# A change to a kernel

A Trainium2 kernel in raw Bass for eight cores. Each change is traced through the code before it is run; then its result is given, and at the end why.

## The inputs

The reference program's inputs, by name, type and shape, before any split over the cores:

~~~text
L0_attn_x: float32 [8, 2048, 1024]
L0_attn_Wq: float32 [1024, 1024]
L0_attn_Wk: float32 [1024, 1024]
L0_attn_Wv: float32 [1024, 1024]
L0_attn_Wo: float32 [1024, 1024]
L0_ffn_ln_gamma: float32 [1024]
L0_ffn_ln_beta: float32 [1024]
L0_ffn_fc1_q: int32 [1024, 4096]
L0_ffn_fc1_scales: float32 [8, 4096]
L0_ffn_fc1_bias: float32 [4096]
L0_ffn_fc2_q: int32 [4096, 1024]
L0_ffn_fc2_scales: float32 [32, 1024]
L0_ffn_fc2_bias: float32 [1024]
~~~

## The kernel

This version passes the check below. Parts that the changes do not touch are left out, as marked.

~~~python
import numpy as np
from contextlib import ExitStack
import concourse.bass as bass
import concourse.mybir as mybir
from concourse.bass_utils import run_bass_kernel_spmd
F32 = mybir.dt.float32
BF16 = mybir.dt.bfloat16
I32 = mybir.dt.int32
AF = mybir.ActivationFunctionType
ALU = mybir.AluOpType
P = 128
T = 2048
# ... lines 13 to 17 left out
NU = 32
NSUB = 16
# ... lines 20 to 32 left out
PO_O = [10312, 12104]
PD_O = [13896, 16384]
WQ_O = 0
WK_O = 2048
WV_O = 4096
SG_O = 6144
# ... lines 39 to 44 stand in the diff
SE_O = 14336
W1_O = [0, 3584]
# ... lines 47 to 57 left out
CHUNKS = [("q", 0, 0), ("k", 0, 0), ("v", 0, 0), ("v", 0, 1)]
# ... lines 59 to 65 left out
def cast_slots():
# ... lines 67 to 71 left out
            out[s + 1] += [CI["v", p // 2, 0], CI["v", p // 2, 1]]
    for j in range(8):
# ... lines 74 to 85 stand in the diff
def z_tile(k):
    return k % 8, 1 - k // 8
# ... lines 88 to 90 left out
def build_nc():
    nc = bass.Bass("TRN2", target_bir_lowering=False)
    def dram(nm, shape, dt=F32, kind="ExternalInput"):
        return nc.dram_tensor(nm, shape, dt, kind=kind).ap()
    x_in = dram("x_in", [T, D])
    xt = dram("xt", [D, T])
    wq = dram("wq", [NP, P, 1024])
# ... lines 98 to 105 stand in the diff
    lnb = dram("lnb", [P, 8])
    identf = dram("identf", [P, P])
    maskw = dram("maskw", [P, 512], BF16)
    outt = dram("outt", [D, T], kind="ExternalOutput")
    st_sc = dram("st_sc", [3, T], kind="Internal")
    o_sc = dram("o_sc", [NP, NTB, P, 1024], BF16, kind="Internal")
    w1_sc = dram("w1_sc", [2 * NSUB, P, 3584], BF16, kind="Internal")
    w2_sc = dram("w2_sc", [2 * NSUB, P, 2048], BF16, kind="Internal")
# ... lines 114 to 117 left out
    sbuf = lambda nm, shape, dt=F32: es.enter_context(nc.sbuf_tensor(nm, shape, dt))
    sem = lambda nm: es.enter_context(nc.semaphore(nm))
    with es:
        RX = sbuf("RX", [P, 16384])
        RH = sbuf("RH", [P, 16384])
        RW = sbuf("RW", [P, RW_N])
# ... lines 124 to 127 left out
        gs = sbuf("gs", [P, 8])
        bs = sbuf("bs", [P, 8])
        BN = sbuf("BN", [P, 12])
        MV = sbuf("MV", [P, 32])
        AV = sbuf("AV", [P, 32])
# ... lines 133 to 137 left out
        XB = RX[:].bitcast(BF16)
        HB = RH[:].bitcast(BF16)
        WB = RW[:].bitcast(BF16)
        HI = RH[:].bitcast(I32)
        WI = RW[:].bitcast(I32)
        def rh(o, n):
            return RH[:, o:o + n]
        def rw(o, n):
            return RW[:, o:o + n]
# ... lines 147 to 150 left out
        def hi_t(R, tb, kt, o=0, n=512):
            a = tb * 8192 + kt * 1024 + o
            return R[:, a:a + n]
        def lo_t(R, tb, kt, o=0, n=512):
            a = tb * 8192 + kt * 1024 + 512 + o
            return R[:, a:a + n]
        def split_at(ci):
            kind, i, c = CHUNKS[ci]
            if kind == "q":
                h = 2 * (WQ_O + 1024 * (i % 2))
            elif kind == "k":
                h = 2 * (WK_O + 1024 * (i % 2))
            elif kind == "o":
                h = 2 * (WO_O + 1024 * i)
            else:
# ... lines 166 to 175 stand in the diff
        def zt(H, nt, blk):
            t = 8 * (1 - blk) + nt
# ... lines 178 to 193 left out
        xnl = [sem("xnl%d" % i) for i in range(16)]
# ... lines 195 to 200 left out
        st2 = sem("st2")
        hrw = sem("hrw")
# ... lines 203 to 214 stand in the diff
        ad = sem("ad")
        ktd = sem("ktd")
# ... lines 217 to 235 left out
        wev = sem("wev")
        sst = [sem("sst%d" % i) for i in range(2)]
# ... lines 238 to 243 stand in the diff
        htm = sem("htm")
        hhi = sem("hhi")
        hlo = sem("hlo")
        hos = sem("hos")
        hrd = [sem("hrd%d" % i) for i in range(7)]
        w1l = [sem("w1l%d" % i) for i in range(2)]
# ... lines 250 to 256 left out
        zd = sem("zd")
# ... lines 258 to 273 left out
        def _(sync):
            def load_x_rows(b):
                for tt in range(4):
                    if b >= 2:
                        sync.wait_ge(thd, 8 * (b - 1))
                    r = 4 * b + tt
                    sync.dma_start(out=rt(b, tt), in_=x_in[r * P:(r + 1) * P, :]
                                   ).then_inc(xnl[r], 16)
            def load_chunk(ci):
                kind, i, c = CHUNKS[ci]
                if ci >= 2:
                    sync.wait_ge(wlo, ci - 1)
                src = {"q": wq, "k": wk, "v": wv, "o": wo}[kind]
# ... lines 287 to 309 stand in the diff
            load_chunk(1)
            sync.dma_start(out=mask[:], in_=maskw).then_inc(ldc, 16)
            load_x_rows(1)
            sync.dma_start(out=gs[:], in_=lng).then_inc(ldc, 16)
            sync.dma_start(out=bs[:], in_=lnb).then_inc(ldc, 16)
            sync.dma_start(out=b1s[:], in_=b1).then_inc(ldc, 16)
# ... lines 316 to 336 stand in the diff
                                   in_=HB[:, 2 * OS_O + 1024 * (u % 2):
                                          2 * OS_O + 1024 * (u % 2) + 1024]
                                   ).then_inc(ost[u % 2], 16)
                if p == 7:
                    sync.wait_ge(kd, 28 + b + 1)
                    sync.wait_ge(ost[b % 2], 16 * ((24 + b) // 2 + 1))
                    sync.dma_start(
                        out=XB[:, b * 8192:b * 8192 + 7 * 1024]
# ... lines 345 to 357 stand in the diff
                        sync.wait_ge(hmu, 4)
                    for j in range(3):
                        sync.dma_start(
                            out=rw(XR_O + 1024 * j, 1024),
                            in_=st_sc[j:j + 1, 1024 * H:1024 * H + 1024]
                            .partition_broadcast(P)).then_inc(hrl, 16)
                if n == 0:
                    sync.wait_ge(kd, NU)
                elif n == 1:
                    sync.wait_ge(vd, 64)
                    sync.wait_ge(wlo, NCH)
                else:
                    sync.wait_ge(hlo, n - 1)
# ... lines 371 to 375 left out
                sync.dma_start(out=rw(d, 3072).rearrange("r (j w) -> r j w", j=2)[:, :, 0:512],
                               in_=src[:, :, t + 512:t + 1024]).then_inc(hxl[n % 2], 16)
            def keep_2x(n):
                H, k = divmod(n, 4)
# ... lines 380 to 385 stand in the diff
            for n in range(8):
                if n + 1 < 8:
                    keep_2x(n + 1)
                if n >= 4:
                    sync.wait_ge(hlo, n + 1)
# ... lines 391 to 402 stand in the diff
                sync.dma_start(out=XB[:, o:o + 4096].rearrange("r (c w) -> r c w", c=2),
                               in_=w2_sc[i:i + 2].rearrange("c r w -> r c w")
                               ).then_inc(w2l[g % 2], 16)
# ... lines 406 to 412 left out
            def load_fp(f):
# ... lines 414 to 418 left out
                sync.dma_start(out=rh(FX_O + 512, 512), in_=s_sc[nt, blk]).then_inc(fpl, 16)
            def keep_fp(f):
                nt, blk = z_tile(f)
                sync.wait_ge(fpo, f + 1)
                sync.dma_start(out=outt[nt * P:nt * P + P, TB * blk:TB * blk + TB],
                               in_=rh(FX_O, 512)).then_inc(fps, 16)
            def load_last(e):
                nt, blk = z_tile(e)
                sync.dma_start(out=fx(e, 0),
# ... lines 428 to 440 stand in the diff
            for g in range(NST):
                H, i = divmod(g, NSUB)
# ... lines 443 to 454 stand in the diff
                        sync.wait_ge(ypd, 7 * g + m + 1)
                        o = 512 * PR[m][1]
                        for lo in range(2):
                            sync.dma_start(
                                out=HB[:, 0:4 * 7168].rearrange("r (k w) -> r k w", k=4)[
# ... lines 460 to 465 stand in the diff
                if g == NST - 3:
# ... lines 467 to 473 left out
            sync.wait_ge(ypd, 7 * NST)
# ... lines 475 to 487 left out
        def _(gpsimd):
            def split_lo(ci):
                h, l = split_at(ci)
# ... lines 491 to 512 stand in the diff
                gpsimd.wait_ge(hrl, 48 * (n // 4 + 1))
                a = rw(d + 512, 1024).rearrange("r (j t) -> r j t", j=2)
                b = rw(d, 3072).rearrange("r (j w) -> r j w", j=2)[:, :, 0:512]
                for j, t in ((0, a), (1, b)):
                    m = rw(XR_O + 512 * j, 512).unsqueeze(1).broadcast_to([P, 2, TB])
                    gpsimd.tensor_tensor(t, t, m, ALU.subtract).then_inc(hsb, 1)
            def h_op(n, lo):
                R, o = (HB, 7168 * n) if n < 4 else (XB, 0)
# ... lines 521 to 538 stand in the diff
                        for k in range(3):
# ... lines 540 to 553 stand in the diff
                gpsimd.wait_ge(yhi, 4 * g + q + 1)
                gpsimd.tensor_tensor(WB[:, y + 512:y + 1024], rw(YT_O + 512 * q, 512),
                                     WB[:, y:y + 512], ALU.subtract).then_inc(yop, 1)
            for g in range(NST):
                y_lo(g, 0)
                for f in fin_step(g):
# ... lines 560 to 564 left out
                    gpsimd.drain()
# ... lines 566 to 569 left out
            for e in list(range(12)) + [12, 14]:
# ... lines 571 to 573 left out
                gpsimd.tensor_tensor(z, z, fx(e, 0), ALU.add).then_inc(oev, 1)
        @block.vector
        def _(vector):
            def newton(y, a, t, out):
                vector.tensor_tensor(t, y, y, ALU.mult)
                vector.drain()
                vector.tensor_tensor(t, t, a, ALU.mult)
                vector.drain()
                vector.tensor_scalar(t, t, -0.5, 1.5, ALU.mult, ALU.add)
# ... lines 583 to 598 stand in the diff
                vector.drain()
                vector.scalar_tensor_tensor(a[:, 4:8].unsqueeze(2), a[:, 0:4].unsqueeze(2),
                                            EPS_LN, mv[:, :, 1:2], ALU.mult, ALU.add)
# ... lines 602 to 607 stand in the diff
                vector.tensor_copy(SR[:, 32 + 4 * b:36 + 4 * b], NW[:, 8 * b + 4:8 * b + 8])
                vector.drain()
                vector.engine_nop().then_inc(rst, 1)
                for tt in range(4):
                    i = 4 * b + tt
                    xn = rt(b, tt)
# ... lines 614 to 631 stand in the diff
            def max_q(u):
# ... lines 633 to 635 left out
                vector.scalar_tensor_tensor(
                    rh(QB_O + 512 * (u % 2), 512), rh(TQ_O, 512), EPS_PHI, bank(0),
                    ALU.add, ALU.max).then_inc(qev, 1)
            def min_k(u):
                vector.wait_ge(kd, u + 1)
                vector.tensor_scalar_min(rh(TK_O, 512), bank(1), CLIP).then_inc(kmn, 1)
            def max_k(u):
# ... lines 643 to 645 left out
                vector.scalar_tensor_tensor(
                    rh(KB_O + 512 * (u % 2), 512), rh(TK_O, 512), EPS_PHI, bank(1),
                    ALU.add, ALU.max).then_inc(kev, 1)
            def masks(u):
                if u >= 1:
                    vector.wait_ge(cd, 2 * u)
                for i in range(2):
                    vector.wait_ge(ad, 2 * u + i + 1)
                    vector.tensor_tensor(rh(AM_O + 512 * i, 512), bank(3 + i), mask[:],
                                         ALU.mult).then_inc(aev, 1)
            def states(u):
                b = u % 4
                for c in range(4):
# ... lines 659 to 673 left out
                    vector.drain()
                vector.engine_nop().then_inc(sev, 1)
            def divide(u):
# ... lines 677 to 685 left out
                vector.drain()
                for i in range(2):
                    g = bank(6 + i, 0, 260).rearrange("r (g e) -> r g e", e=65)
                    inst = vector.tensor_tensor(
# ... lines 690 to 694 left out
                    if i == 1:
                        inst.then_inc(nev, 1)
# ... lines 697 to 702 left out
            def o_lo(u):
                h, l = o_parts(u)
                vector.wait_ge(ohi, u + 1)
                vector.tensor_tensor(l, bank(5), h, ALU.subtract).then_inc(olo, 1)
            def h_unit(n):
# ... lines 708 to 711 left out
                for j, t in ((0, a), (1, b)):
                    vector.wait_ge(hsb, 2 * n + j + 1)
                    m = rw(XR_O + 1024 + 512 * j, 512).unsqueeze(1).broadcast_to([P, 2, TB])
                    inst = vector.scalar_tensor_tensor(
                        rw(d + 2048 + 1024 * j, 1024).rearrange("r (j t) -> r j t", j=2),
                        t, 2.0, m, ALU.mult, ALU.mult)
                    if j == 1:
                        inst.then_inc(h2x, 1)
                vector.drain()
                for j, t in ((0, a), (1, b)):
                    m = rw(XR_O + 2048 + 512 * j, 512).unsqueeze(1).broadcast_to([P, 2, TB])
                    inst = vector.tensor_tensor(t, t, m, ALU.mult)
                    if j == 1:
                        inst.then_inc(hmu, 1)
                vector.drain()
# ... lines 727 to 735 stand in the diff
                vector.tensor_tensor(rw(d + 3072, 512), rw(d + 1536, 512), rw(d, 512),
                                     ALU.subtract)
                vector.drain()
                vector.tensor_tensor(rw(d + 2560, 512), rw(d + 1536, 512), rw(d + 2048, 512),
                                     ALU.subtract)
                vector.drain()
                vector.tensor_tensor(rw(d + 3584, 512), rw(d + 1024, 512), rw(d + 2560, 512),
                                     ALU.subtract).then_inc(htm, 1)
# ... lines 744 to 749 left out
            max_q(0)
# ... lines 751 to 777 stand in the diff
                H = s // NSUB
# ... lines 779 to 782 left out
                vector.wait_ge(zd, zi + 1)
# ... lines 784 to 788 left out
                else:
                    vector.wait_ge(zev, zi - 15)
                    vector.tensor_tensor(z, src, z, ALU.add).then_inc(zev, 1)
# ... lines 792 to 809 left out
            def add_2x(H, k):
                nt, blk = z_tile(k)
                vector.wait_ge(zxl, 16 * (16 * H + k + 1))
                vector.drain()
                vector.tensor_tensor(zt(H, nt, blk), zt(H, nt, blk), rh(XB_O, 512), ALU.add
                                     ).then_inc(zxa, 1)
                vector.drain()
            def g_mul(e):
# ... lines 818 to 821 left out
                vector.tensor_tensor(z, z, fx(e, 512), ALU.mult).then_inc(gmu, 1)
                if e in (13, 15):
                    vector.wait_ge(gmu, e + 1)
                    vector.tensor_tensor(z, z, fx(e, 0), ALU.add).then_inc(oed, 1)
# ... lines 826 to 842 left out
        def _(scalar):
# ... lines 844 to 849 stand in the diff
                    scalar.wait_ge(kd, 4 * (i - 1))
                if kind == "v" and i >= 1:
                    scalar.wait_ge(vd, 16 * i)
# ... lines 853 to 855 left out
            def root(b):
                scalar.wait_ge(lst, b + 1)
                scalar.activation(LT[:, 8:16], AV[:, 8 * b:8 * b + 8], AF.Ln)
                scalar.drain()
                scalar.activation(LT[:, 0:8], LT[:, 8:16], AF.Exp, scale=-0.5
                                  ).then_inc(lse, 1)
            def x_hi(b):
# ... lines 863 to 877 stand in the diff
                scalar.drain()
                scalar.activation(rh(at, 512), rh(at, 512), AF.Ln, bias=1.0
                                  ).then_inc(landed, 1)
            def v_out(v, tt):
                g, b = divmod(v, 4)
                scalar.wait_ge(vd, 4 * v + tt + 1)
# ... lines 884 to 888 left out
            def k_rows(u):
# ... lines 890 to 892 left out
                scalar.copy(rh(KN_O, 512), bank(5)).then_inc(kne, 1)
            def o_hi(u):
# ... lines 895 to 898 left out
                else:
# ... lines 900 to 902 left out
                    h = HB[:, o:o + 512]
                scalar.copy(h, bank(5)).then_inc(ohi, 1)
# ... lines 905 to 911 stand in the diff
            def s_keep(i):
                tb, jt = divmod(i, 8)
# ... lines 914 to 921 stand in the diff
                    scalar.wait_ge(qev, NU)
                    scalar.wait_ge(kev, NU)
# ... lines 924 to 936 stand in the diff
            x_hi(0)
            root(1)
# ... lines 939 to 941 left out
            soft(kmn, 0, TK_O, 0, kln)
# ... lines 943 to 948 stand in the diff
                v = 4 * (nu // 8) + nu % 4
# ... lines 950 to 952 left out
                if nv:
# ... lines 954 to 967 stand in the diff
                    soft(kmn, 0, TK_O, nu, kln)
                if u == NU - 1:
                    wo_out(0)
# ... lines 971 to 981 stand in the diff
                if g >= 1:
                    scalar.wait_ge(yad, 7 * (g - 1) + 2)
                scalar.copy(rw(U1_O, 512), bank(ybank(g, 0))).then_inc(ycp, 1)
            def y_silu(g, q):
# ... lines 986 to 990 left out
                scalar.activation(t, t, AF.Silu, bias=b1s[:, f:f + 1]).then_inc(ysl, 1)
                scalar.wait_ge(ysl, 4 * g + q + 1)
                if g >= 2 and q == 0:
                    scalar.wait_ge(zd, 16 * (g - 1))
                scalar.copy(WB[:, y:y + 512], t).then_inc(yhi, 1)
            for g in range(NST):
                copy_p(g)
                y_silu(g, 0)
                for f in fin_step(g):
# ... lines 1000 to 1002 left out
                    scalar.wait_ge(zev, 16 * NSUB)
# ... lines 1004 to 1006 left out
            for e in range(16):
                nt, blk = z_tile(e)
                z = zt(1, nt, blk)
                scalar.wait_ge(zev, 16 * (NST - 1) + e + 1)
# ... lines 1011 to 1014 left out
        def _(tensor):
# ... lines 1016 to 1019 left out
            def proj_q(u, half):
# ... lines 1021 to 1027 left out
                for kt in range(4 * half, 4 * half + 4):
                    inst = mm3(bank(0), WB[:, w + 128 * kt:w + 128 * kt + 128],
# ... lines 1030 to 1032 left out
                if half == 1:
                    inst.then_inc(qd, 1)
            def proj_k(u, half):
# ... lines 1036 to 1042 left out
                for kt in range(4 * half, 4 * half + 4):
                    inst = mm3(bank(1), WB[:, w + 128 * kt:w + 128 * kt + 128],
# ... lines 1045 to 1049 left out
            def proj_v(v, tt):
# ... lines 1051 to 1056 left out
                for kt in range(8):
                    inst = mm3(bank(2, 0, 256), hi_t(XB, b, kt, 128 * tt, 128),
# ... lines 1059 to 1063 left out
            def scores(u):
# ... lines 1065 to 1070 left out
                for c in range(4):
                    for h in range(2):
                        r0, r1 = 64 * h, 64 * h + 64
                        inst = tensor.matmul(
# ... lines 1075 to 1080 left out
                for c in range(4):
                    inst = tensor.transpose(bank(5, 128 * c, 128), rh(k + 128 * c, 128), ident[:])
                inst.then_inc(ktd, 1)
            def state_steps(u):
# ... lines 1085 to 1090 left out
                for c in range(4):
                    if not (b == 3 and c == 3):
                        inst = tensor.matmul(
# ... lines 1094 to 1099 left out
            def outputs(u):
# ... lines 1101 to 1104 left out
                for c in range(4):
                    first = b == 0 and c == 0
                    for h in range(2):
                        inst = tensor.matmul(
# ... lines 1109 to 1111 left out
                    for h in range(2):
                        r0, r1 = 64 * h, 64 * h + 64
                        if not first:
                            inst = tensor.matmul(
# ... lines 1116 to 1121 left out
            def turn(u):
                tensor.wait_ge(nev, u + 1)
                for c in range(4):
                    inst = tensor.transpose(bank(5, 128 * c, 128), rw(NM_O + 128 * c, 128),
                                            ident[:])
                inst.then_inc(dd, 1)
            def wo_mm(i, half):
# ... lines 1129 to 1144 left out
                for kt in range(4 * half, 4 * half + 4):
                    inst = mm3(bank(i % 4), WB[:, w + 128 * kt:w + 128 * kt + 128],
# ... lines 1147 to 1151 left out
            def turn_x(b):
                tensor.wait_ge(hrw, 4 * b + 4)
                for kt in range(8):
                    if 8 * b + kt >= 2:
                        tensor.wait_ge(xlo, 8 * b + kt - 1)
                    for tt in range(4):
                        inst = tensor.transpose(
# ... lines 1159 to 1207 left out
            def y_half(g, r):
# ... lines 1209 to 1224 left out
                for k in range(2 * (r % 2), 2 * (r % 2) + 2):
# ... lines 1226 to 1229 left out
                    inst = mm3(bank(ybank(g, m)), WB[:, a:a + 128],
# ... lines 1231 to 1233 left out
                if r % 2 == 1:
                    inst.then_inc(ypd, 1)
            def z_mm(s, k):
# ... lines 1237 to 1245 left out
                for i in range(2):
                    a = 2 * W2_O[s % 2] + 2048 * i + 128 * nt
                    y = 2 * YO_O[s % 2] + 1024 * (2 * i + blk)
                    inst = mm3(bank(3 + zi % 5), XB[:, a:a + 128], XB[:, a + 1024:a + 1024 + 128],
                               WB[:, y:y + 512], WB[:, y + 512:y + 1024],
                               start=(i == 0), stop=(i == 1))
                inst.then_inc(zd, 1)
# ... lines 1253 to 1267 left out
def _w1_parts(a, rows):
    a = a.reshape(2, 2, 2, rows, NSUB, 2, P)
# ... lines 1270 to 1278 stand in the diff
    f32 = lambda a: np.ascontiguousarray(np.asarray(a, dtype=np.float32))
    i32 = lambda a: np.ascontiguousarray(np.asarray(a, dtype=np.int32))
    x = f32(L0_attn_x)
    def by_rows(w, n):
        w = f32(w).reshape(D // n, n, 8, P)
        return np.ascontiguousarray(w.transpose(0, 3, 2, 1).reshape(D // n, P, 8 * n))
    common = {
        "wq": by_rows(L0_attn_Wq, P), "wk": by_rows(L0_attn_Wk, P),
# ... lines 1287 to 1293 stand in the diff
        "lnb": np.ascontiguousarray(f32(L0_ffn_ln_beta).reshape(8, P).T),
        "identf": np.eye(P, dtype=np.float32),
# ... lines 1296 to 1304 left out
~~~

## The check

Each version is built for the chip and then run in the instruction-level simulator with its race detector on. The run must end, and the outputs must be finite and agree with the reference within bounds. A version can fail by a data race, a semaphore race, a deadlock, NaN or inf, wrong values, a read of memory that it has not written, or a refusal by the build. The simulator fills memory that was never written with NaN and refuses most reads of bytes that still belong to an earlier tile.

## Change 1, to the kernel above

~~~diff
--- before.py
+++ after.py
@@ -39,6 +39,8 @@
 WO_O = 8192
 NM_O = 18432
 RT_O = [8192, 12288]
+PO2_O = [8192, 9984]
+PD2_O = [12288, 14336]
 RW_N = 19456
 XD_O = [0, 4096]
 XR_O = 16384
@@ -74,12 +76,15 @@
         out[26 + j // 2].append(CI["o", j, 0])
     return out
 SPLIT = cast_slots()
-def prep_slots():
-    out = {u: [2 * u + 2, 2 * u + 3] for u in range(-1, NU - 1)}
-    out[NU - 1] = []
-    return out
-PREP = prep_slots()
-NPREP = 4 * NSUB
+NPAIR = 2 * NSUB
+def prep_at(k):
+    if k % 2 == 0 or k == 1:
+        return 0
+    return 1 if k < 28 else 2
+def po_at(k):
+    return 1 if k % 2 == 1 and 3 <= k < 26 else 0
+def same_place(at, k):
+    return max([j for j in range(k) if at(j) == at(k)], default=None)
 NST = 2 * NSUB
 def fin_step(g):
     return [2 * (g - 18), 2 * (g - 18) + 1] if 18 <= g < 26 else []
@@ -98,8 +103,8 @@
     wk = dram("wk", [NP, P, 1024])
     wv = dram("wv", [4, P, 2048])
     wo = dram("wo", [8, P, 1024])
-    fq = dram("fq", [NPREP, P, 1024], I32)
-    fs = dram("fs", [NPREP, 1024])
+    fq = dram("fq", [2, NPAIR, P, 1024], I32)
+    fs = dram("fs", [2, NPAIR, 1024])
     b1 = dram("b1", [P, 32])
     b2 = dram("b2", [P, 8])
     lng = dram("lng", [P, 8])
@@ -166,10 +171,26 @@
                 h = 2 * WV_O + 1024 * c
                 return h, h + 2048
             return h, h + 1024
-        def pd(hu, o, n):
-            return rh(PD_O[0] + o, n) if hu % 2 == 0 else rw(PD_O[1] + o, n)
-        def po(hu, o, n):
-            a = 2 * PO_O[hu % 2] + o
+        def pd(k, kind, o, n):
+            at = prep_at(k)
+            if at == 2:
+                if kind == 0:
+                    return rw(WV_O + o, n)
+                return rw(WQ_O + o, n) if o < 1024 else rw(WK_O + o - 1024, n)
+            if at == 1:
+                return rw(PD2_O[kind] + o, n)
+            return rw(PD_O[1] + o, n) if kind else rh(PD_O[0] + o, n)
+        def pint(k, kind):
+            at = prep_at(k)
+            if at == 0 and kind == 0:
+                return HI[:, PD_O[0]:PD_O[0] + 1024]
+            o = [PD_O, PD2_O, [WV_O, WQ_O]][at][kind]
+            return WI[:, o:o + 1024]
+        def po(k, kind, o, n):
+            if po_at(k):
+                a = 2 * PO2_O[kind] + o
+                return WB[:, a:a + n]
+            a = 2 * PO_O[kind] + o
             return HB[:, a:a + n]
         def rt(b, tt):
             return rw(RT_O[b % 2] + 1024 * tt, 1024)
@@ -203,12 +224,12 @@
         thd = sem("thd")
         xhi = sem("xhi")
         xlo = sem("xlo")
-        pql = [sem("pql%d" % i) for i in range(2)]
-        pdq = sem("pdq")
+        pql = [[sem("pql%d%d" % (i, j)) for j in range(2)] for i in range(2)]
+        pdq = [sem("pdq%d" % i) for i in range(2)]
         psm = sem("psm")
-        phi = sem("phi")
-        plo = sem("plo")
-        pst = [sem("pst%d" % i) for i in range(2)]
+        phi = [sem("phi%d" % i) for i in range(2)]
+        plo = [sem("plo%d" % i) for i in range(2)]
+        pst = [[sem("pst%d%d" % (i, j)) for j in range(2)] for i in range(2)]
         qd = sem("qd")
         kd = sem("kd")
         vd = sem("vd")
@@ -238,6 +259,8 @@
         hrl = sem("hrl")
         hxl = [sem("hxl%d" % i) for i in range(2)]
         hsb = sem("hsb")
+        hxr = sem("hxr")
+        hxh = sem("hxh")
         h2x = sem("h2x")
         h2s = sem("h2s")
         hmu = sem("hmu")
@@ -287,23 +310,28 @@
                 sync.dma_start(out=rw(SG_O + 1024 * (ci % 2), 1024),
                                in_=src[i][:, 1024 * c:1024 * c + 1024]
                                ).then_inc(wsl[ci % 2], 16)
-            def load_prep(hu):
-                if hu >= 2:
-                    sync.wait_ge(plo, hu - 1)
-                I = [HI, WI][hu % 2]
-                o = PD_O[hu % 2]
-                sync.dma_start(out=I[:, o:o + 1024], in_=fq[hu]).then_inc(pql[hu % 2], 16)
-                sync.dma_start(out=pd(hu, 1024, 1024),
-                               in_=fs[hu:hu + 1, :].partition_broadcast(P)
-                               ).then_inc(pql[hu % 2], 16)
-            def keep_prep(hu):
-                sync.wait_ge(plo, hu + 1)
-                if hu % 2 == 0:
-                    sync.dma_start(out=w1_sc[hu // 2], in_=po(hu, 0, 3584)
-                                   ).then_inc(pst[0], 16)
-                else:
-                    sync.dma_start(out=w2_sc[hu // 2], in_=po(hu, 0, 2048)
-                                   ).then_inc(pst[1], 16)
+            def load_prep(k):
+                j = same_place(prep_at, k)
+                if k == 3:
+                    sync.wait_ge(thd, 32)
+                if k == 29:
+                    sync.wait_ge(vd, 64)
+                    sync.wait_ge(qd, 28)
+                    sync.wait_ge(kd, 28)
+                for kind in range(2):
+                    if j is not None:
+                        sync.wait_ge(plo[kind], j + 1)
+                    sync.dma_start(out=pint(k, kind), in_=fq[kind, k]
+                                   ).then_inc(pql[kind][k % 2], 16)
+                    sync.dma_start(out=pd(k, kind, 1024, 1024),
+                                   in_=fs[kind, k:k + 1, :].partition_broadcast(P)
+                                   ).then_inc(pql[kind][k % 2], 16)
+            def keep_prep(k):
+                for kind in range(2):
+                    sync.wait_ge(plo[kind], k + 1)
+                    dst, n = [(w1_sc, 3584), (w2_sc, 2048)][kind]
+                    sync.dma_start(out=dst[k], in_=po(k, kind, 0, n)
+                                   ).then_inc(pst[kind][k % 2], 16)
             load_x_rows(0)
             sync.dma_start(out=ident[:], in_=identf).then_inc(ldc, 16)
             load_chunk(0)
@@ -316,21 +344,21 @@
             sync.dma_start(out=b2s[:], in_=b2).then_inc(ldc, 16)
             load_chunk(2)
             load_chunk(3)
-            for hu in PREP[-1]:
-                load_prep(hu)
             load_x_rows(2)
+            load_prep(0)
             load_x_rows(3)
             for u in range(NU):
                 p, b = divmod(u, 4)
+                if u + 1 < NPAIR:
+                    load_prep(u + 1)
+                if u >= 1:
+                    keep_prep(u - 1)
                 if u == 0:
                     for ci in SPLIT[1]:
                         load_chunk(ci)
                 if 1 <= u < NU - 1:
                     for ci in SPLIT[u + 1]:
                         load_chunk(ci)
-                for hu in PREP[u]:
-                    load_prep(hu)
-                    keep_prep(hu - 2)
                 if u < 28:
                     sync.wait_ge(olo, u + 1)
                     sync.dma_start(out=o_sc[p, b],
@@ -345,13 +373,13 @@
                         .rearrange("r (p w) -> r p w", p=7),
                         in_=o_sc[0:7, b].rearrange("p r w -> r p w")
                     ).then_inc(orl[b], 16)
-            keep_prep(NPREP - 2)
-            keep_prep(NPREP - 1)
+            keep_prep(NPAIR - 1)
             def load_h(n):
                 H, k = divmod(n, 4)
                 if k == 0:
                     if H == 0:
-                        sync.wait_ge(plo, NPREP)
+                        for kind in range(2):
+                            sync.wait_ge(plo[kind], NPAIR)
                         sync.wait_ge(dd, NU)
                         sync.wait_ge(st2, 48)
                     else:
@@ -380,6 +408,12 @@
                 sync.wait_ge(h2x, n + 1)
                 sync.dma_start(out=r_sc[H, k], in_=rw(XD_O[n % 2] + 2048, 2048)
                                ).then_inc(h2s, 16)
+            def load_w1(g):
+                o = 2 * W1_O[g % 2]
+                i = 2 * (g % NSUB)
+                sync.dma_start(out=WB[:, o:o + 7168].rearrange("r (c w) -> r c w", c=2),
+                               in_=w1_sc[i:i + 2].rearrange("c r w -> r c w")
+                               ).then_inc(w1l[g % 2], 16)
             load_h(0)
             load_h(1)
             keep_2x(0)
@@ -391,12 +425,10 @@
                     sync.dma_start(out=h_sc[n - 4], in_=XB[:, 0:7168]).then_inc(hos, 16)
                 if n + 2 < 8:
                     load_h(n + 2)
-            def load_w1(g):
-                o = 2 * W1_O[g % 2]
-                i = 2 * (g % NSUB)
-                sync.dma_start(out=WB[:, o:o + 7168].rearrange("r (c w) -> r c w", c=2),
-                               in_=w1_sc[i:i + 2].rearrange("c r w -> r c w")
-                               ).then_inc(w1l[g % 2], 16)
+                if n >= 6:
+                    for j in range(2):
+                        sync.wait_ge(pst[0][j], 16 * (NPAIR // 2))
+                    load_w1(n - 6)
             def load_w2(g):
                 o = 2 * W2_O[g % 2]
                 i = 2 * (g % NSUB)
@@ -428,13 +460,9 @@
                                in_=xt[nt * P:nt * P + P, 1024 + TB * blk:1024 + TB * blk + TB]
                                ).then_inc(fxl[e], 16)
                 sync.dma_start(out=fx(e, 512), in_=s_sc[nt, 2 + blk]).then_inc(fxl[e], 16)
-            for i in range(2):
-                sync.wait_ge(pst[i], 16 * (NPREP // 2))
-                sync.wait_ge(sst[i], 16 * 16)
-            sync.wait_ge(hlo, 8)
+            for j in range(2):
+                sync.wait_ge(pst[1][j], 16 * (NPAIR // 2))
             sync.wait_ge(h2s, 16 * 8)
-            load_w1(0)
-            load_w1(1)
             sync.wait_ge(wod, 32)
             load_w2(0)
             load_w2(1)
@@ -443,12 +471,12 @@
                 if 4 <= i < 12:
                     load_2x(H, 2 * (i - 4))
                     load_2x(H, 2 * (i - 4) + 1)
+                if g == NSUB:
+                    for j in range(2):
+                        sync.wait_ge(sst[j], 16 * 16)
                 for f in fin_step(g):
                     load_fp(f)
                     keep_fp(f)
-                if 1 <= g < NST - 1:
-                    sync.wait_ge(zd, 16 * g)
-                    load_w2(g + 1)
                 if g == NSUB - 1:
                     sync.wait_ge(hos, 16 * 4)
                     for m in range(7):
@@ -460,6 +488,9 @@
                                     :, :, o + 3584 * lo:o + 3584 * lo + 512],
                                 in_=h_sc[:, :, o + 3584 * lo:o + 3584 * lo + 512]
                                 .rearrange("k r w -> r k w")).then_inc(hrd[m], 16)
+                if 1 <= g < NST - 1:
+                    sync.wait_ge(zd, 16 * g)
+                    load_w2(g + 1)
                 if g + 2 < NST:
                     sync.wait_ge(ypd, 7 * (g + 1))
                     load_w1(g + 2)
@@ -491,22 +522,21 @@
                 gpsimd.wait_ge(whi, ci + 1)
                 gpsimd.tensor_tensor(WB[:, l:l + 1024], rw(SG_O + 1024 * (ci % 2), 1024),
                                      WB[:, h:h + 1024], ALU.subtract).then_inc(wlo, 1)
-            def p_sums(hu):
-                gpsimd.wait_ge(pdq, hu + 1)
-                gpsimd.tensor_tensor(pd(hu, 1024, 256), pd(hu, 0, 256), pd(hu, 768, 256), ALU.add)
-                gpsimd.tensor_tensor(pd(hu, 1536, 256), pd(hu, 256, 256), pd(hu, 0, 256),
-                                     ALU.subtract)
+            def p_sums(k):
+                a = lambda o: pd(k, 0, o, 256)
+                gpsimd.wait_ge(pdq[0], k + 1)
+                gpsimd.tensor_tensor(a(1024), a(0), a(768), ALU.add)
+                gpsimd.tensor_tensor(a(1536), a(256), a(0), ALU.subtract)
                 gpsimd.drain()
-                gpsimd.tensor_tensor(pd(hu, 1280, 256), pd(hu, 1024, 256), pd(hu, 256, 256),
-                                     ALU.subtract)
+                gpsimd.tensor_tensor(a(1280), a(1024), a(256), ALU.subtract)
                 gpsimd.drain()
-                gpsimd.tensor_tensor(pd(hu, 1792, 256), pd(hu, 512, 256), pd(hu, 1280, 256),
-                                     ALU.subtract).then_inc(psm, 1)
-            def p_lo(hu):
-                gpsimd.wait_ge(phi, hu + 1)
-                o, n = [(256, 1792), (0, 1024)][hu % 2]
-                gpsimd.tensor_tensor(po(hu, n, n), pd(hu, o, n), po(hu, 0, n),
-                                     ALU.subtract).then_inc(plo, 1)
+                gpsimd.tensor_tensor(a(1792), a(512), a(1280), ALU.subtract).then_inc(psm, 1)
+            def p_lo(k):
+                for kind in range(2):
+                    gpsimd.wait_ge(phi[kind], k + 1)
+                    o, n = [(256, 1792), (0, 1024)][kind]
+                    gpsimd.tensor_tensor(po(k, kind, n, n), pd(k, kind, o, n), po(k, kind, 0, n),
+                                         ALU.subtract).then_inc(plo[kind], 1)
             def h_sub(n):
                 d = XD_O[n % 2]
                 gpsimd.wait_ge(hxl[n % 2], 32 * (n // 2 + 1))
@@ -521,18 +551,16 @@
                 return R[:, o + 3584 * lo:o + 3584 * lo + 3584]
             def h_lo(n):
                 gpsimd.wait_ge(hhi, n + 1)
-                gpsimd.tensor_tensor(h_op(n, 1), rw(XD_O[n % 2] + 512, 3584), h_op(n, 0),
-                                     ALU.subtract).then_inc(hlo, 1)
+                gpsimd.tensor_tensor(h_op(n, 1)[:, 1536:3584], rw(XD_O[n % 2] + 2048, 2048),
+                                     h_op(n, 0)[:, 1536:3584], ALU.subtract).then_inc(hlo, 1)
             for ci in range(4):
                 split_lo(ci)
-            p_sums(0)
             for u in range(NU):
+                if u >= 1:
+                    p_lo(u - 1)
                 for ci in SPLIT[u]:
                     split_lo(ci)
-                for hu in PREP[u - 1]:
-                    p_lo(hu)
-                for hu in PREP[u][0:1]:
-                    p_sums(hu)
+                p_sums(u)
                 if u == 3:
                     gpsimd.wait_ge(rst, 4)
                     with nc.allow_non_contiguous_dma(reason="token statistics to rows"):
@@ -540,14 +568,13 @@
                             gpsimd.dma_start(
                                 out=st_sc[k].rearrange("(i r) -> r i", r=P),
                                 in_=SR[:, 16 * k:16 * k + 16]).then_inc(st2, 16)
+            p_lo(NU - 1)
             h_sub(0)
             h_sub(1)
-            for n in range(0, 8, 2):
+            for n in range(8):
                 h_lo(n)
-                h_lo(n + 1)
                 if n + 2 < 8:
                     h_sub(n + 2)
-                    h_sub(n + 3)
             def y_lo(g, q):
                 i, blk = YQ[q]
                 y = 2 * YO_O[g % 2] + 1024 * (2 * i + blk)
@@ -583,16 +610,16 @@
                 vector.drain()
                 vector.tensor_tensor(out, t, y, ALU.mult)
                 vector.drain()
-            def row_stats(b):
-                for tt in range(4):
-                    i = 4 * b + tt
-                    vector.wait_ge(xnl[i], 16)
-                    xn = rt(b, tt)
-                    vector.bn_stats(BN[:, 0:6], xn[:, 0:512])
-                    vector.bn_stats(BN[:, 6:12], xn[:, 512:1024])
-                    vector.drain()
-                    vector.bn_aggr(MV[:, 2 * i:2 * i + 2], BN[:])
-                    vector.drain()
+            def row_sums(b, tt):
+                i = 4 * b + tt
+                vector.wait_ge(xnl[i], 16)
+                xn = rt(b, tt)
+                vector.bn_stats(BN[:, 0:6], xn[:, 0:512])
+                vector.bn_stats(BN[:, 6:12], xn[:, 512:1024])
+                vector.drain()
+                vector.bn_aggr(MV[:, 2 * i:2 * i + 2], BN[:])
+                vector.drain()
+            def row_vars(b):
                 mv = MV[:, 8 * b:8 * b + 8].rearrange("r (i k) -> r i k", k=2)
                 a = AV[:, 8 * b:8 * b + 8]
                 vector.tensor_scalar_add(a[:, 0:4].unsqueeze(2), mv[:, :, 1:2], EPS_LN)
@@ -602,6 +629,8 @@
                 vector.tensor_copy(SR[:, 4 * b:4 * b + 4].unsqueeze(2), mv[:, :, 0:1])
                 vector.drain()
                 vector.engine_nop().then_inc(lst, 1)
+            def row_norm(b):
+                a = AV[:, 8 * b:8 * b + 8]
                 vector.wait_ge(lse, b + 1)
                 newton(LT[:, 0:8], a, LT[:, 16:24], NW[:, 8 * b:8 * b + 8])
                 vector.tensor_copy(SR[:, 16 + 4 * b:20 + 4 * b], NW[:, 8 * b:8 * b + 4])
@@ -614,18 +643,21 @@
                     vector.tensor_scalar(xn, xn, MV[:, 2 * i:2 * i + 1],
                                          NW[:, 8 * b + tt:8 * b + 1 + tt],
                                          ALU.subtract, ALU.mult).then_inc(hrw, 1)
+            def row_stats(b):
+                for tt in range(4):
+                    row_sums(b, tt)
+                row_vars(b)
+                row_norm(b)
             def x_lo(b):
                 for kt in range(8):
                     vector.wait_ge(xhi, 8 * b + kt + 1)
                     vector.tensor_tensor(lo_t(XB, b, kt), bank(6 + kt % 2), hi_t(XB, b, kt),
                                          ALU.subtract).then_inc(xlo, 1)
-            def p_dequant(hu):
-                vector.wait_ge(pql[hu % 2], 32 * (hu // 2 + 1))
-                I = [HI, WI][hu % 2]
-                o = PD_O[hu % 2]
-                vector.scalar_tensor_tensor(pd(hu, 0, 1024), I[:, o:o + 1024], -128.0,
-                                            pd(hu, 1024, 1024), ALU.add, ALU.mult
-                                            ).then_inc(pdq, 1)
+            def p_dequant(k, kind):
+                vector.wait_ge(pql[kind][k % 2], 32 * (k // 2 + 1))
+                vector.scalar_tensor_tensor(pd(k, kind, 0, 1024), pint(k, kind), -128.0,
+                                            pd(k, kind, 1024, 1024), ALU.add, ALU.mult
+                                            ).then_inc(pdq[kind], 1)
             def min_q(u):
                 vector.wait_ge(qd, u + 1)
                 vector.tensor_scalar_min(rh(TQ_O, 512), bank(0), CLIP).then_inc(qmn, 1)
@@ -727,9 +759,13 @@
                 for j in range(2):
                     kt = k + 4 * j
                     h = rw(d + 1024 * j, 1024)
-                    vector.tensor_scalar(h, h, gs[:, kt:kt + 1], bs[:, kt:kt + 1],
-                                         ALU.mult, ALU.add)
-                vector.drain()
+                    inst = vector.tensor_scalar(h, h, gs[:, kt:kt + 1], bs[:, kt:kt + 1],
+                                                ALU.mult, ALU.add)
+                inst.then_inc(hxr, 1)
+                R, o = (HB, 7168 * n) if n < 4 else (XB, 0)
+                vector.wait_ge(hxh, n + 1)
+                vector.tensor_tensor(R[:, o + 3584:o + 5120], rw(d + 512, 1536), R[:, o:o + 1536],
+                                     ALU.subtract)
                 vector.wait_ge(h2s, 16 * (n + 1))
                 vector.tensor_tensor(rw(d + 2048, 512), rw(d, 512), rw(d + 512, 512),
                                      ALU.subtract)
@@ -751,27 +787,33 @@
             min_k(0)
             max_k(0)
             x_lo(1)
-            for hu in PREP[-1]:
-                p_dequant(hu)
+            row_stats(2)
             for u in range(NU):
                 nu = u + 1
                 masks(u)
                 if nu < NU:
                     min_q(nu)
-                if u < 2:
-                    row_stats(u + 2)
+                if u == 0:
+                    row_sums(3, 0)
+                    row_sums(3, 1)
                 states(u)
                 if nu < NU:
                     max_q(nu)
+                if u == 0:
+                    row_sums(3, 2)
+                    row_sums(3, 3)
+                    row_vars(3)
+                p_dequant(u, 0)
                 divide(u)
+                p_dequant(u, 1)
                 if nu < NU:
                     min_k(nu)
                     max_k(nu)
+                if u == 0:
+                    row_norm(3)
                 o_lo(u)
                 if u < 2:
                     x_lo(u + 2)
-                for hu in PREP[u]:
-                    p_dequant(hu)
             for n in range(8):
                 h_unit(n)
             def z_add(s, k):
@@ -844,6 +886,12 @@
             def split_hi(ci):
                 kind, i, c = CHUNKS[ci]
                 h, _ = split_at(ci)
+                if kind == "o" and i == 0:
+                    scalar.wait_ge(pst[0][1], 16 * 13)
+                    scalar.wait_ge(pst[1][1], 16 * 13)
+                if kind == "o" and i == 4:
+                    scalar.wait_ge(plo[0], 28)
+                    scalar.wait_ge(plo[1], 28)
                 if kind == "q" and i >= 2:
                     scalar.wait_ge(qd, 4 * (i - 1))
                 if kind == "k" and i >= 2:
@@ -863,15 +911,19 @@
                 for kt in range(8):
                     scalar.wait_ge(thd, 8 * b + kt + 1)
                     scalar.copy(hi_t(XB, b, kt), bank(6 + kt % 2)).then_inc(xhi, 1)
-            def p_hi(hu):
-                if hu % 2 == 0:
-                    scalar.wait_ge(psm, hu // 2 + 1)
-                else:
-                    scalar.wait_ge(pdq, hu + 1)
-                if hu >= 2:
-                    scalar.wait_ge(pst[hu % 2], 16 * (hu // 2))
-                o, n = [(256, 1792), (0, 1024)][hu % 2]
-                scalar.copy(po(hu, 0, n), pd(hu, o, n)).then_inc(phi, 1)
+            def p_hi(k):
+                j = same_place(po_at, k)
+                for kind in range(2):
+                    if kind == 0:
+                        scalar.wait_ge(psm, k + 1)
+                    else:
+                        scalar.wait_ge(pdq[1], k + 1)
+                    if j is not None:
+                        scalar.wait_ge(pst[kind][j % 2], 16 * (j // 2 + 1))
+                    if k == 3:
+                        scalar.wait_ge(thd, 24)
+                    o, n = [(256, 1792), (0, 1024)][kind]
+                    scalar.copy(po(k, kind, 0, n), pd(k, kind, o, n)).then_inc(phi[kind], 1)
             def soft(done, tmp, at, u, landed):
                 scalar.wait_ge(done, u + 1)
                 scalar.activation(rh(at, 512), rh(at, 512), AF.Exp)
@@ -905,7 +957,7 @@
             def wo_out(i):
                 scalar.wait_ge(wod, i + 1)
                 if i < 2:
-                    scalar.wait_ge(plo, NPREP)
+                    scalar.wait_ge(plo[0], NPAIR - 1)
                 else:
                     scalar.wait_ge(sst[i % 2], 16 * (i // 2))
                 scalar.copy(rh(SE_O + 512 * (i % 2), 512), bank(i % 4)).then_inc(wev, 1)
@@ -914,8 +966,8 @@
                 scalar.wait_ge(wev, i + 1)
                 scalar.dma_start(out=s_sc[jt, tb], in_=rh(SE_O + 512 * (i % 2), 512)
                                  ).then_inc(sst[i % 2], 16)
-            def h_hi(n):
-                scalar.wait_ge(htm, n + 1)
+            def h_x(n):
+                scalar.wait_ge(hxr, n + 1)
                 if n == 0:
                     scalar.wait_ge(cd, 2 * NU)
                     scalar.wait_ge(sev, NU)
@@ -924,13 +976,18 @@
                     scalar.wait_ge(nev, NU)
                     for j in range(2):
                         scalar.wait_ge(ost[j], 16 * 14)
-                        scalar.wait_ge(pst[j], 16 * (NPREP // 2))
+                        for kind in range(2):
+                            scalar.wait_ge(pst[kind][j], 16 * (NPAIR // 2))
                 if n == 4:
                     scalar.wait_ge(wod, 8)
                 if n >= 5:
                     scalar.wait_ge(hos, 16 * (n - 4))
                 R, o = (HB, 7168 * n) if n < 4 else (XB, 0)
-                scalar.copy(R[:, o:o + 3584], rw(XD_O[n % 2] + 512, 3584)).then_inc(hhi, 1)
+                scalar.copy(R[:, o:o + 1536], rw(XD_O[n % 2] + 512, 1536)).then_inc(hxh, 1)
+            def h_t(n):
+                R, o = (HB, 7168 * n) if n < 4 else (XB, 0)
+                scalar.wait_ge(htm, n + 1)
+                scalar.copy(R[:, o + 1536:o + 3584], rw(XD_O[n % 2] + 2048, 2048)).then_inc(hhi, 1)
             root(0)
             split_hi(0)
             split_hi(1)
@@ -943,6 +1000,8 @@
             x_hi(1)
             for tt in range(4):
                 v_out(0, tt)
+                if tt == 1:
+                    root(2)
             for u in range(NU):
                 nu = u + 1
                 nv = nu < NU and (nu // 4) % 2 == 0
@@ -954,14 +1013,12 @@
                     v_out(v, 1)
                 if nu < NU:
                     soft(qmn, 0, TQ_O, nu, qln)
-                if u < 2:
-                    root(u + 2)
                 if nv:
                     v_out(v, 2)
                 for ci in SPLIT[u]:
                     split_hi(ci)
-                for hu in PREP[u - 1]:
-                    p_hi(hu)
+                if u == 0:
+                    root(3)
                 if nv:
                     v_out(v, 3)
                 if nu < NU:
@@ -971,11 +1028,14 @@
                 o_hi(u)
                 if u < 2:
                     x_hi(u + 2)
+                p_hi(u)
             for i in range(1, 32):
                 wo_out(i)
                 s_keep(i - 1)
-                if i >= 4 and i % 3 == 1 and (i - 4) // 3 < 8:
-                    h_hi((i - 4) // 3)
+                if i in (6, 9, 12, 15, 18, 21, 24, 27):
+                    h_x(i // 3 - 2)
+                if i in (7, 10, 13, 16, 19, 22, 25, 28):
+                    h_t(i // 3 - 2)
             s_keep(31)
             def copy_p(g):
                 scalar.wait_ge(ypd, 7 * g + 1)
@@ -1270,9 +1330,8 @@
     a = np.stack([a[j, :, :, :, :, i] for i, j in _QUAD])
     return a.transpose(4, 1, 3, 0, 2, 5).reshape(NSUB, 2, rows, 1024)
 def _prep(w1, w2, rows):
-    return np.ascontiguousarray(
-        np.stack([w1.reshape(2 * NSUB, rows, 1024), w2.reshape(2 * NSUB, rows, 1024)], axis=1)
-        .reshape(NPREP, rows, 1024))
+    return np.ascontiguousarray(np.stack([w1.reshape(NPAIR, rows, 1024),
+                                          w2.reshape(NPAIR, rows, 1024)]))
 def kernel(L0_attn_x, L0_attn_Wq, L0_attn_Wk, L0_attn_Wv, L0_attn_Wo,
            L0_ffn_ln_gamma, L0_ffn_ln_beta, L0_ffn_fc1_q, L0_ffn_fc1_scales,
            L0_ffn_fc1_bias, L0_ffn_fc2_q, L0_ffn_fc2_scales, L0_ffn_fc2_bias):
@@ -1287,7 +1346,7 @@
         "wv": by_rows(L0_attn_Wv, 256), "wo": by_rows(L0_attn_Wo, P),
         "fq": _prep(_w1_parts(i32(L0_ffn_fc1_q), P), i32(L0_ffn_fc2_q), P),
         "fs": _prep(_w1_parts(f32(L0_ffn_fc1_scales), 1), f32(L0_ffn_fc2_scales), 1
-                    ).reshape(NPREP, 1024),
+                    ).reshape(2, NPAIR, 1024),
         "b1": np.ascontiguousarray(f32(L0_ffn_fc1_bias).reshape(32, P).T),
         "b2": np.ascontiguousarray(f32(L0_ffn_fc2_bias).reshape(8, P).T),
         "lng": np.ascontiguousarray(f32(L0_ffn_ln_gamma).reshape(8, P).T),
~~~

### Trace

1. The diff in order.
- Constants: `PO2_O`, `PD2_O` in RW; `PREP` gives way to `NPAIR`=32, `prep_at`, `po_at`, `same_place`.
- `fq`/`fs` become `[2, NPAIR, ...]`, with `_prep` to match.
- `pd`, `pint`, `po` now take (k, kind).
- `pql`, `pdq`, `phi`, `plo`, `pst` are split by kind, some by parity; `hxr`, `hxh` are new.
- Sync: `load_prep`, `keep_prep`, their order in the u loop, `load_w1` moved earlier, `load_w2` moved later, `sst` wait moved.
- GpSimd: `p_sums`, `p_lo`, `h_lo` halved.
- Vector: `row_stats` split, `p_dequant` by kind, x low part in `h_unit`.
- Scalar: `split_hi` waits, `p_hi`, `wo_out` wait, `h_x`/`h_t`.

2. Shapes. `_prep` stacks two arrays of 32 × rows × 1024, so `fq` is [2, 32, 128, 1024] and `fs` reshapes to [2, 32, 1024]. `fq[kind, k]` is [128, 1024], matching `pint`. These agree.

3. Places. `prep_at`: 0, 1 and every even k give 0; odd 3 to 27 give 1; 29 and 31 give 2. `po_at`: odd 3 to 25 give 1, all else 0. PO2 kind 0 takes 3584 bf16, words 8192 to 9984; kind 1 takes 2048 bf16, words 9984 to 11008. PD2 takes 12288 to 14336 and 14336 to 16384. Place 2 takes WV 4096 to 6144, WQ 0 to 1024 and WK 2048 to 3072. No pair of these overlaps.

4. Does place 1 overwrite rows of x still in use? `RT_O` spans 8192 to 16384. `load_prep(3)` waits `thd` 32, which is all four blocks of eight counts, and `p_hi(3)` waits `thd` 24, past block 2 in the lower half. Both overlaps are covered.

5. Does a wo chunk overwrite PO2 or PD2? Chunk o0 at 8192 is split in slot 26 after `pst[0][1]` and `pst[1][1]` reach 16*13. Odd k from 1 to 25 number 13, so the last PO2 store has landed. Chunk o4 at 12288 waits `plo` 28, which covers k=27, the last in PD2. Both close.

6. Place 2: `load_prep(29)` waits `vd` 64, `qd` 28, `kd` 28. Units 0 to 27 cover p=0 to 6; p=7 uses the odd q and k slots at 1024 and 3072, outside the range. That closes.

7. The sync order at the first trips. Inside the loop stand, in this order, `if u + 1 < NPAIR: load_prep(u + 1)` and then `if u >= 1: keep_prep(u - 1)`. Before the loop, `load_prep(0)` has j=None and no wait. At u=0, `load_prep(1)` has `prep_at(1)`=0 and j=0, so it waits `plo[0] >= 1` and `plo[1] >= 1`.
Can these come? `p_dequant(0, 0)` and `p_dequant(0, 1)` follow the loads, `p_sums(0)` gives `psm` 1, and `p_hi(0)` has j=None, so it waits on no store and gives `phi` 1. GpSimd's `p_lo(0)` opens u=1 and gives `plo` 1. No store is needed, so this wait itself adds no return to sync; the remaining u=0 work includes unprinted lines.

8. Sync at u=1: the first call is `load_prep(2)`. `prep_at(2)`=0, and the earlier members of place 0 are k=0 and k=1, so j=1. The line `sync.wait_ge(plo[kind], j + 1)` therefore asks `plo[0] >= 2` before any load of k=2. The next call, `keep_prep(0)`, stands behind it on the same queue.
Who brings `plo[0]` to 2? Only `p_lo` increments it. `p_lo(0)` gives 1 and `p_lo(1)` gives 2. `p_lo(1)` first executes `gpsimd.wait_ge(phi[kind], k + 1)`, that is `phi[0] >= 2`. Only `p_hi(1)` gives that second increment.

9. What does `p_hi(1)` need? `po_at(1)`: k is odd but fails 3 <= k, so the result is 0, the same as `po_at(0)`. Hence j=0. For kind 0 it waits `psm >= 2` and then `scalar.wait_ge(pst[kind][j % 2], 16 * (j // 2 + 1))`, which is `pst[0][0] >= 16`. The copy that increments `phi[0]` stands after that wait.
`pst[0][0]` is incremented only by `keep_prep` with even k. The first is `keep_prep(0)`, queued on sync behind `load_prep(2)`. No store of an even pair has been issued earlier: u=0 runs no `keep_prep`.

10. Is this really closed into a ring? Sync holds at `plo[0] >= 2`; GpSimd holds at `phi[0] >= 2`; scalar holds at `pst[0][0] >= 16`; the increment is behind sync's wait. A timing difference cannot help, since all three are explicit semaphore waits in separate instruction streams. The Trainium skill's overview states that engines run in parallel, each with its own instruction stream, and synchronize only through semaphores; the debugging page names an unsatisfiable set of waits as a cause of a hang. No other printed writer can satisfy one of the three.

11. Could a different k avoid it later? For k=4 at u=3, `load_prep(4)` has j=2 and waits `plo` 3; `p_hi(2)` waits on the store of k=1, issued at u=2. There the two places alternate and the ring would not form. The fault is specific to k=0 and k=1 sharing both the input place and the output place, so the special case `or k == 1` decides it. It is met on every schedule.

12. Remaining places, briefly. `h_x` copies columns 0 to 1536 and gives `hxh`; vector subtracts into 3584 to 5120 after `hxh` n+1; `h_t` and `h_lo` cover 1536 to 3584 and its low half. The columns add up. The early `load_w1(0)` follows `hlo` 7 and all kind 0 stores. Its target, words 0 to 3584, lies in the even XD buffer whose last user is n=6; the store of 2x there reads 2048 to 4096, and its `h2s` wait for n=6 stands in `h_unit` before `htm`, which precedes `hlo`. That closes too.

13. Weighing: the ring of steps 8 to 10 is certain and is met at unit 1, before the late phases start. No earlier fault appears in the printed lines of the new accesses. The forecast is that sync, scalar and GpSimd stop on `plo[0]`, `pst[0][0]` and `phi[0]`, and the run never ends.

Verdict before the run: it deadlocks (chance of passing: 3 in 100).

### Result

The version deadlocked.

~~~text
DeadlockException: Deadlock detected!
simulate(): machine quiescent with 5 timeline(s) still parked — deadlock:
  Core 0: ACT waits for SP, SP waits for PL, PL waits for ACT.
  Core 0: ACT is stuck at I-6365 (EventSemaphore, just before kernel.py:926): pst00 (Sem140) is 0 and must be >= 16. SP I-105 (DMACopy, kernel.py:333) would add 16, but comes 7 instructions after I-98, where SP is stuck; 15 more instructions would add to it.
  Core 0: SP is stuck at I-98 (EventSemaphore, just before kernel.py:324): plo0 (Sem138) is 1 and must be >= 2. PL I-984 (TensorTensor, kernel.py:538) would add 1, but comes 1 instruction after I-983, where PL is stuck; 30 more instructions would add to it.
  Core 0: PL is stuck at I-983 (EventSemaphore, just before kernel.py:538): phi0 (Sem136) is 1 and must be >= 2. ACT I-6366 (TensorCopy, kernel.py:926) would add 1, but comes 1 instruction after I-6365, where ACT is stuck; 30 more instructions would add to it.
  Core 0: PE is stuck at I-8904 (EventSemaphore, just before kernel.py:1077): vev (Sem158) is 12 and must be >= 13. ACT I-6371 (TensorCopy, kernel.py:938) would add 1, but comes 6 instructions after I-6365, where ACT is stuck; 51 more instructions would add to it.
  Core 0: DVE is stuck at I-2142 (EventSemaphore, just before kernel.py:663): qd (Sem144) is 3 and must be >= 4. PE I-8940 (Matmult, kernel.py:1079) would add 1, but comes 36 instructions after I-8904, where PE is stuck; 28 more instructions would add to it.
~~~

## Trying a fix

Steps 8 to 10 found this ring. The message's SP line has `plo0` at 1 of 2, its PL line `phi0` at 1 of 2 and its ACT line `pst00` at 0 of 16. `keep_prep(0)` needs only counts of 1, so it must stand before `load_prep(2)`.

~~~diff
--- before.py
+++ after.py
@@ -350,8 +350,8 @@
             for u in range(NU):
                 p, b = divmod(u, 4)
+                if u >= 1:
+                    keep_prep(u - 1)
                 if u + 1 < NPAIR:
                     load_prep(u + 1)
-                if u >= 1:
-                    keep_prep(u - 1)
                 if u == 0:
                     for ci in SPLIT[1]:
~~~

`keep_prep(0)` is issued at `plo` 1, so `pst00` reaches 16 and `p_hi(1)` and `p_lo(1)` can release `load_prep(2)`. Where `j` is `u - 1`, load and store wait for the same `plo` counts, so the swap adds no wait there except that the kind 0 load now also follows the `plo[1]` count. At k=29 the load now also follows `plo` 28, which orders its `pql` increments after the waits for k=27. The late phase has never run, and its left-out lines are the main risk. Chance of passing: 84 in 100.

The patched version failed with a data race.

~~~text
RaceCondition: Single-core race (core 0)
WRITE(RW) without proper synchronization with prior op READ(RW) which is Pool instruction #255, but this WRITE is only synchronized with Pool instructions through #254.
Prior Instruction I-1420 :  PL TensorTensor out=[dt.bfloat16@RX_set+5120:[[32768, 128], [1, 2048]]] in=[dt.float32@RW_set+6144:[[19456, 128], [1, 2048]], dt.bfloat16@RX_set+1536:[[32768, 128], [1, 2048]]] op=AluOpType.subtract  update:S[hlo]++1
Current Instruction I-7396 : ACT TensorCopy out=[dt.bfloat16@RW_set+14336:[[38912, 128], [1, 512]]] in=[dt.float32@RW_set+11264:[[19456, 128], [1, 512]]]  update:S[yhi]++1
~~~

### A second try, on top of the first

The ring is gone; a race that it hid now shows. The Prior line is `h_lo` with output in RX, so `n >= 4`; its RW read at 6144 is `XD_O[1] + 2048`, so `n` is odd, likely 7. It reads words 6144 to 8192. The Current line is `y_silu`, writing RW bf16 14336, which is word 7168. The moved `load_w1(0)` follows `hlo` 7, where the old block waited for `hlo` 8 first. The first `y` products can thus finish before `h_lo(7)`. Step 12 checked the target of `load_w1(0)`, not this later write. The first `yhi` copy needs `hlo` 8. That count follows `hhi`, `htm` and `h2s` for n=7, so the store of 2x is covered too. Waiting there keeps the early load; later copies follow on scalar's queue.

~~~diff
--- before.py
+++ after.py
@@ -1051,4 +1051,6 @@
                 scalar.activation(t, t, AF.Silu, bias=b1s[:, f:f + 1]).then_inc(ysl, 1)
                 scalar.wait_ge(ysl, 4 * g + q + 1)
+                if g == 0 and q == 0:
+                    scalar.wait_ge(hlo, 8)
                 if g >= 2 and q == 0:
                     scalar.wait_ge(zd, 16 * (g - 1))
~~~

Scalar has issued `h_t(7)` before any `y_silu`, and `h_lo(7)` stands before `y_lo` on GpSimd, so the new wait closes no ring. `hlo` ends at 8, so no uncounted increment can follow. The remaining risk is the `sst` wait moved to `g == NSUB`: `load_2x` writes at `XB_O`, whose value is left out, and would race if it overlapped `SE_O`. The two finishing buffers leave room for a layout without that overlap. Chance of passing: 82 in 100.

The patched version passed the check.

The pass confirms both hunks together. The first try's run showed the swap alone ending the ring; the patched version was not run on a chip. The patch cures both faults and keeps the early `load_w1(0)`. The wait for `hlo` 8 gives up the overlap of `h_lo(7)` with the first `yhi` copy, which the shared words forbid. The swap makes `load_prep(29)`, where `j` is None, follow `plo` 28. The try's remark on `XB_O` and room for a layout guessed at left-out values; the pass reported no race there.

## Why change 1 failed

The ring's rule comes from the code: every increment sits behind a wait in it. Before the change, a load waited only for half `hu - 2`, whose cast needed the store of `hu - 4`, already issued. A chip would hang too. The race's rule: a load that no longer stands behind a wait also takes the work that it sets going out from behind that wait, unless something else still holds that work behind it. The old block waited for `hlo` 8 before `load_w1(0)`, which protected the first `yhi` copy.

The trace in hindsight. The forecast of a deadlock was right. Steps 8 to 10 decided it, and the message gives the same three waits. It also confirms step 7, since `plo0` reached 1.

Step 11's claim that later pairs escape recounts correctly: `load_prep(4)` waits for `plo` 3, while `p_hi(2)` needs the store of k=1, issued at u=2. Its reason is not exact. The ring needs k=1 and k=2 to share an input place, so that `load_prep(2)` waits for k=1, and k=0 and k=1 to share an output place, so that `p_hi(1)` waits for the store of k=0. That k=0 and k=1 share an input place only gives `load_prep(1)` a wait that is met. At k=4 the input places alternate, but k=1 and k=2 still share an output place. The case `or k == 1` does decide it, since without it `load_prep(2)` would wait only for k=0. The runs after the swap met no further ring.

Step 12 was wrong to close the early `load_w1(0)`, because it checked only that load's target. It did not ask what moving that load ahead of `hlo` 8 lets start early: the `y_silu` copy into words that `h_lo(7)` still reads. The deadlock hid that race, and the first try's run showed it. In the patched version the copy waits for `hlo` 8.

To carry over. When buffers are re-placed, so that a load or a cast waits for a different trip, recheck the order of load and store calls on the issuing queue: a load that waits for a consumer must not stand before the store which that consumer's wait needs. When a load is moved ahead of a wait, check the writes of everything that the load sets going, as well as its own target.
